# A change to a kernel

A Trainium2 kernel in raw Bass. Each change is traced through the code before it is run; then its result is given, and at the end why.

## The inputs

From the reference program:

~~~python
kernel_name = 'mk_vit_tower_postln_d2_tok_img256_r4_8ef08d'
~~~

The reference program's inputs, by name, type and shape:

~~~text
x: float32 [64, 1, 84, 84]
L0_tok_W: float32 [7, 64]
L0_tok_b: float32 [64]
L0_attn_Q: float32 [64, 64]
L0_attn_K: float32 [64, 64]
L0_attn_V: float32 [64, 64]
L0_ffn_Wr: float32 [64, 8]
L0_ffn_br: float32 [8]
L0_ffn_W1: float32 [8, 64, 64]
L0_ffn_b1: float32 [8, 64]
L0_ffn_g1: float32 [8, 64]
L0_ffn_be1: float32 [8, 64]
L0_ffn_m1: float32 [8, 64]
L0_ffn_v1: float32 [8, 64]
L0_ffn_W2: float32 [8, 64, 64]
L0_ffn_b2: float32 [8, 64]
L0_ffn_g2: float32 [8, 64]
L0_ffn_be2: float32 [8, 64]
L0_ffn_m2: float32 [8, 64]
L0_ffn_v2: float32 [8, 64]
L0_ffn_Wo: float32 [8, 64, 64]
L0_ffn_bo: float32 [8, 64]
L1_attn_E: float32 [64, 256]
L1_attn_Dx: float32 [256, 64]
L1_attn_Dy: float32 [256, 64]
L1_ffn_W_gat: float32 [64, 16]
L1_ffn_att_src: float32 [4, 4]
L1_ffn_att_dst: float32 [4, 4]
L1_ffn_b_gat: float32 [16]
L1_ffn_ln_gamma: float32 [16]
L1_ffn_ln_beta: float32 [16]
L1_ffn_W1: float32 [4, 64, 128]
L1_ffn_b1: float32 [4, 128]
L1_ffn_W2: float32 [4, 128, 64]
L1_ffn_b2: float32 [4, 64]
L1_ffn_edge_index: int32 [2, 262144]
~~~

## The kernel

This version passes the check below. Parts that the changes do not touch are left out, as marked.

~~~python
from contextlib import ExitStack
import numpy as np
import concourse.bass as bass
from concourse import mybir
ALU = mybir.AluOpType
ACT = mybir.ActivationFunctionType
F32 = mybir.dt.float32
BF16 = mybir.dt.bfloat16
I32 = mybir.dt.int32
AX_X = mybir.AxisListType.X
B, IMG = 64, 84
T, D = 64, 64
NTOK = B * T
P = 128
# ... lines 15 to 33 left out
RUN = 2
# ... lines 35 to 38 left out
SORTED = 256
SHIFT = SORTED.bit_length() - 1
RB = SORTED // 16
EARLY_SORT = 14
ALWAYS = 10
ASKED = ((10,), (11, 12), (13, 14, 15))
SENT = 16 * ALWAYS
# ... lines 46 to 81 left out
def shape_constants():
# ... lines 83 to 96 left out
    return {
# ... lines 98 to 103 left out
        "c_later": np.triu(np.ones((P, P), np.float32), 1),
# ... lines 105 to 111 left out
    def then(self, ins):
        self.mark(ins)
        self.wait()
# ... lines 115 to 120 left out
    def mark(self, ins):
        ins.then_inc(self.sem, 1)
        self.n += 1
        return self.n
# ... lines 125 to 128 left out
    st = ExitStack()
    st.sb = lambda name, shape, dt=F32: st.enter_context(nc.sbuf_tensor(name, shape, dt))
    st.sem = lambda name: new_semaphore(nc, G, name)
    return st
def new_semaphore(nc, G, name):
    G.semaphores.append(nc.alloc_semaphore(name=name))
# ... lines 135 to 139 left out
    G.semaphores = []
LG = 4
LC = NC // LG
class LayerNorm:
# ... lines 144 to 154 left out
    def vector(self, dve):
        self.add_squares(dve)
        self.sum_ready_for_act(dve)
        self.scale(dve)
# ... lines 159 to 168 left out
    def scale(self, dve):
# ... lines 170 to 181 left out
    def root(self, act, eps):
        act.wait_ge(self.sum_ready, 1)
        act.activation(self.std[:, :], self.sum[:, :], ACT.Sqrt, bias=eps, scale=1.0 / D).then_inc(self.std_ready, 1)
# ... lines 185 to 187 left out
def centre(dve, own, x, total, shape):
    own.then(dve.tensor_reduce(total, x, AX_X, ALU.add))
    own.then(dve.scalar_tensor_tensor(out=x, in0=total.unsqueeze(len(shape) - 1).to_broadcast(shape), scalar=-1.0 / D,
# ... lines 191 to 195 left out
class ToFeatures:
    def __init__(self, st, name, src, dst, ready, bank0=0):
# ... lines 198 to 203 left out
    def tensor(self, pe, G):
        for g in range(NG):
            pe.wait_ge(self.ready, g + 1)
            for i in range(CPT):
                c = g * GC + 2 * i
                ins = pe.transpose(self.bank(G, g)[:, i * P:(i + 1) * P],
                                   self.src[:, c:c + 2, :].rearrange("p c d -> p (c d)"), G.ident[:, :])
# ... lines 211 to 224 left out
def tokens_and_counts(nc, G, A):
    with stage(nc, G) as st:
# ... lines 227 to 236 left out
        W = SPREAD // 2
        hot = [st.sb(f"dst_one_hot{u}", [P, W // RUN, P, RUN], BF16) for u in range(2)]
        spare = hot[1][:, :, :, :].rearrange("p b v i -> p (b v i)")
# ... lines 240 to 242 left out
        zero = st.sb("zero_weights", [P, P], BF16)
# ... lines 244 to 275 left out
        with nc.Block() as block:
            @block.sync
            def _(sp):
# ... lines 279 to 285 left out
                sp.dma_start(G.ident[:, :], A["c_ident"]).then_inc(c_in, 16)
            @block.scalar
            def _(act):
# ... lines 289 to 309 left out
                def signs_of(q):
# ... lines 311 to 313 left out
                    for k in range(SIGNS):
                        ins = act.activation(hot[q % 2][:, :, 64 + HOTS + k, :], x, ACT.Sign, bias=edge[:, k:k + 1])
# ... lines 316 to 337 left out
            def _(pe):
# ... lines 339 to 352 left out
                def embed(j):
                    if j == 7:
                        pe.wait_ge(h_act, 1)
                    for v in range(NOP):
                        y = Y[:, v, :, :].rearrange("w (r u b) i -> w u r (b i)", u=2, b=2)
                        for u in range(2):
                            ins = pe.matmul(G.bank[1 + j % 7][rows_of(u), 0:NTOK // 16], Wj[:, j * NOP + v, :],
                                            y[:, u, :, :], start=(v == 0), stop=(v == NOP - 1),
                                            skip_group_check=True)
                    ins.then_inc(h_mm, 1)
                def count(u):
                    for e in range(0, W, PAIR):
                        b, i = e // RUN, e % RUN
                        ins = pe.matmul(G.bank[0][:, 0:P], hot[u][:, b, 0:64, i:i + PAIR],
                                        hot[u][:, b, 64:P, i:i + PAIR], start=False, stop=True,
                                        skip_group_check=True)
# ... lines 369 to 372 left out
                pe.matmul(G.bank[0][:, 0:P], zero[:, :], zero[:, :], start=True, stop=True)
                pe.wait_ge(hot_s, 1)
                pe.wait_ge(signs_s, 1)
                count(0)
                for j in range(4, 8):
                    embed(j)
                for q in range(1, NS):
                    pe.wait_ge(hot_s, q + 1)
                    pe.wait_ge(signs_s, q + 1)
                    count(q % 2)
# ... lines 383 to 389 left out
            def _(dve):
                o = Steps(dve, own)
                dve.memset(zero[:, :], 0.0).then_inc(zero_s, 1)
# ... lines 393 to 422 left out
                def one_hots(q):
                    for half_of, at, values in ((hi, 0, 64), (lo, 64, HOTS)):
                        x = half_of[:, q * W:(q + 1) * W].rearrange("p (b i) -> p b i", i=RUN)
                        for v in range(values):
                            ins = dve.tensor_scalar(hot[q % 2][:, :, at + v, :], x, float(v), None, ALU.is_equal)
# ... lines 428 to 476 left out
def scatter_last_batch(G, A, pool, scat, rounds):
    m, n = rounds_to_scatter(G, pool)
    for j in rounds:
        with pool.If(m - n * RB > j - RB):
            scatter_round(G, A, pool, j, scat)
def wait_for_scatter(G, pool, scat, rounds):
    m, n = rounds_to_scatter(G, pool)
    for j in rounds:
        with pool.If(m - n * RB > j - RB):
            if j == rounds[-1]:
                pool.wait_ge(scat, 256 * len(rounds))
            else:
                with pool.If(m - n * RB < j + 2 - RB):
                    pool.wait_ge(scat, 256 * (j - rounds[0] + 1))
class Experts0Weights:
    def __init__(self, st):
# ... lines 493 to 503 left out
        self.scale = st.sb("e0_a2_diagonal", [P, NPAIR, P])
        self.bias = st.sb("e0_b2_by_expert", [P, NPAIR, EXP0])
        self.ones = st.sb("e0_ones", [P, P])
# ... lines 507 to 533 left out
    def constants(self, dve):
        dve.memset(self.eps[:, :], BN_EPS).then_inc(self.var_s, 1)
        o = self.steps = Steps(dve, self.own)
        o.mark(dve.memset(self.ones[:, :], 1.0))
        o.mark(dve.memset(self.bias[:, :, :], 0.0))
        dve.wait_ge(self.loaded, 192)
        centre(dve, o, self.Wo[:, :, :, :].rearrange("p u q d -> p (u q) d"),
               self.Wo_sum[:, :, :].rearrange("p u q -> p (u q)"), [P, 2 * NPAIR, D])
        centre(dve, o, self.bo[:, :].unsqueeze(1), self.bo_sum[:, :], [EXP0, 1, D])
    def fold(self, dve, ident):
        o = self.steps
        dve.wait_ge(self.std_s, 2)
        for i in "12":
            x = {n: self.par[n + i][:, :] if i == "1" else self.par[n + i][:, :, :].rearrange("p u q -> p (u q)")
                 for n in ("b", "g", "be", "m", "A", "B", "t")}
            o.then(dve.reciprocal(x["A"], x["t"]))
            o.then(dve.tensor_tensor(x["A"], x["A"], x["g"], ALU.mult))
            o.then(dve.tensor_tensor(x["B"], x["b"], x["m"], ALU.subtract))
            o.then(dve.tensor_tensor(x["B"], x["B"], x["A"], ALU.mult))
            o.then(dve.tensor_tensor(x["B"], x["B"], x["be"], ALU.add))
        o.mark(dve.tensor_scalar(self.par["low2"][:, :, :], self.par["B2"][:, :, :], -1.0, None, ALU.mult))
        for q in range(NPAIR):
            o.mark(dve.tensor_scalar(self.scale[:, q, :], ident[:, :], self.par["A2"][:, 0, q:q + 1], None, ALU.mult))
            for e in range(2):
                o.mark(dve.tensor_copy(self.bias[rows_of(e), q, 2 * q + e:2 * q + e + 1],
                                       self.par["B2"][rows_of(e), 0, q:q + 1]))
        o.wait()
def attention0_sort_and_experts0(nc, G, A):
    w = G.e0
    with stage(nc, G) as st:
        Qw = st.sb("q_w", [D, D])
        Kw = st.sb("k_w", [D, D])
        IV = st.sb("ident_v", [P, 2 * D])
        IVs = st.sb("ident_v_sum", [P, 2])
        iv_s = st.sem("ident_v_centred")
        GT = st.sb("g_t", [P, D])
        Z = st.sb("z_then_h1", [P, NTOK // 2])
        SE = st.sb("scores_and_probs_t_then_h2w", [P, 2 * NC * P])
        S = SE[:, 0:NC * P].rearrange("p (c t) -> p c t", t=P)
        ET = SE[:, NC * P:2 * NC * P].rearrange("p (c t) -> p c t", t=P)
        HVP = st.sb("h_and_v_then_places", [P, NC * 2 * D])
        HV = HVP[:, :].rearrange("p (c f) -> p c f", f=2 * D)
        other = st.sb("other_image", [P, P])
        nmax = st.sb("neg_max", [P, NC])
        rmax = st.sb("row_max", [P, NC])
        rsum = st.sb("row_sum", [P, NC])
        rinv = st.sb("row_inv", [P, NC])
        R = st.sb("rows_sum", [P, NC, D])
        par_in = st.sem("attn0_params_in")
        g_mm = st.sem("g_mm")
        g_kept = st.sem("g_kept")
        z_mm, z_act, hv_mm, hv_act = st.sem("z_mm"), st.sem("z_kept"), st.sem("hv_mm"), st.sem("hv_kept")
        s_mm, s_max, s_neg, s_exp = st.sem("scores_mm"), st.sem("scores_max"), st.sem("scores_neg"), st.sem("probs")
        t_mm, t_act = st.sem("probs_turned"), st.sem("probs_t_kept")
        ao_mm = st.sem("attn_out_mm")
        own_a = st.sem("attn0_dve_steps")
        half_of_s = SE[:, 0:NC * D].rearrange("p (c d) -> p c d", d=D)
        ln0 = LayerNorm(st, "ln0", R, G.tm, half_of_s)
        tf0 = ToFeatures(st, "ln0_turn", G.tm, G.hT, ln0.normed)
        iota = G.iota[:, 0:P]
        later = st.sb("later", [P, P], BF16)
# ... lines 595 to 601 stand in the diff
        full_i = st.sb("bin_raw_i", [P, SORTED], I32)
        bin_i = st.sb("bin_i", [P, SORTED], I32)
        hi_i = st.sb("key_high_i", [P, SORTED], I32)
        lo_i = st.sb("key_low_i", [P, SORTED], I32)
        pad = st.sb("pad_f", [P, SORTED])
        pad_i = st.sb("pad_i", [P, SORTED], I32)
        bin_f = st.sb("bin_f", [P, SORTED])
        bin_b = st.sb("bin_twice_bf16", [P, SORTED, 2], BF16)
        cont = st.sb("same_bin_as_before", [P, SORTED])
        pos = st.sb("place_in_run", [P, SORTED])
        rank = st.sb("rank_f", [P, SORTED])
        hi_f, lo_f = st.sb("key_high_f", [P, SORTED]), st.sb("key_low_f", [P, SORTED])
        rank_i = st.sb("rank_i", [P, SORTED], I32)
        hot = G.hot
        tmax = st.sb("bin_max", [P, 1])
        tmx = st.sb("bin_max_all", [P, 1])
        p_i = st.sb("parts_i", [P, 1], I32)
        r_f = st.sb("rounds_f", [P, 1])
        r_g = st.sb("groups_f", [P, 1])
        asked = st.sb("asked_f", [P, NCH])
        over = st.sb("more_than_sent", [P, 2])
        iota_s, c_in, none_s, none_in = st.sem("iota_s"), st.sem("later_in"), st.sem("empty_ready"), st.sem("emptied")
        tri_s, own0, own, hot_s = (st.sem("triangles"), st.sem("sort_dve_setup"), st.sem("sort_dve_steps"),
                                   st.sem("bin_one_hots"))
        rank_mm, read_s, sum_mm = st.sem("rank_mm"), st.sem("ranks_read"), st.sem("totals_mm")
        idx_s, scat, free = st.sem("slot_index_ready"), st.sem("slots_written"), st.sem("slot_buffers_free")
        asked_s = st.sem("scatter_rounds_ready")
        cnt_s, cmax_s, seen = st.sem("bin_counted"), st.sem("bin_max_ready"), st.sem("slot_index_seen")
        seen_dve, scat_last = st.sem("sort_dve_seen"), st.sem("slots_written_last")
        PER = 512
        cand, both = G.keys[:, 0:CAND], G.keys[:, :]
        feat = st.sb("e0_feat", [P, 2, T])
        gate = st.sb("e0_gate", [P, EXP0])
        gm = st.sb("e0_gate_max", [P, 1])
        gs = st.sb("e0_gate_sum", [P, 1])
        gi = st.sb("e0_gate_inv", [P, 1])
        gT = st.sb("e0_gate_t", [EXP0, P])
        bo2 = st.sb("e0_bo_and_b2", [EXP0, D])
        H1 = Z[:, :].rearrange("p (a u t) -> p a u t", a=2, u=2)
        H2w = SE[:, :].rearrange("p (a u q t) -> p a u q t", a=2, u=2, q=NPAIR)
        place = HVP[:, 0:6 * TILE].bitcast(BF16).rearrange("p (a t r) -> p a t r", a=SEND_BUFS, t=SEND)
        RT = HVP[:, 6 * TILE:7 * TILE]
        wrep = HVP[:, 7 * TILE:8 * TILE].rearrange("p (u q f) -> p u q f", u=2, q=NPAIR)
        keyed = st.sb("rank_prod_then_keyed", [P, SEND_BUFS, 2, SEND, P], BF16)
        prod = keyed[:, 0, :, :, :].rearrange("p k t b -> p (k t b)").bitcast(F32).rearrange("p (t b) -> p t b", b=P)
        later_f = keyed[:, 1, 0, 0:2, :].rearrange("p t b -> p (t b)").bitcast(F32)
        bias_kept = st.sb("e0_bias", [P, D])
        sent_low = st.sb("sent_low", [P, SENT_RANKS])
        mean_sq = st.sb("mean_square_of_ln1", [P, NC])
        own_e = st.sem("e0_dve_steps")
        feat_s, log_mm, neg_s, exp_s = st.sem("e0_feat_s"), st.sem("e0_log_mm"), st.sem("e0_neg"), st.sem("e0_exp")
        gate_s, gT_mm, gT_s, rep_mm = (st.sem("e0_gate_s"), st.sem("e0_gt_mm"), st.sem("e0_gt_s"), st.sem("e0_rep_mm"))
        a2_mm, w2_s, bo_mm, bo_s, bias_mm, tm_s = (st.sem("e0_a2_rows"), st.sem("e0_w2_scaled"), st.sem("e0_bo_mm"),
                                                  st.sem("e0_bo_kept"), st.sem("e0_bias_mm"), st.sem("e0_tokens_biased"))
        l1_mm, l1_s, l2_mm, gw_s, o_mm, o_s = (st.sem("e0_l1_mm"), st.sem("e0_l1_relu"), st.sem("e0_l2_mm"),
                                               st.sem("e0_gated"), st.sem("e0_out_mm"), st.sem("e0_out_kept"))
        folded, kept_s = st.sem("e0_weights_folded"), st.sem("e0_bias_kept")
        rt_mm, rt_s = st.sem("e0_out_by_feature_mm"), st.sem("e0_out_by_feature_kept")
        made_s, sent_s = st.sem("places_made"), st.sem("places_sent")
        ln1 = LayerNorm(st, "ln1", R, G.tm, half_of_s)
        tf1 = ToFeatures(st, "ln1_turn", G.tm, G.hT, ln1.normed)
        N = NG * NPAIR
        LOOKED, MADE = ALWAYS, SENT // SEND
        out_bank = (6, 7, 2, 3)
# ... lines 666 to 672 stand in the diff
        def full_batches(eng):
            return eng.value_load(G.full_batches[0:1, 0:1], min_val=0, max_val=EW // SORTED - 1)
        with nc.Block() as block:
            @block.gpsimd
            def _(pool):
                pool.iota(G.iota[:, :], [[1, SENT_RANKS]], base=0, channel_multiplier=0,
                          allow_small_or_imprecise_dtypes=True).then_inc(iota_s, 1)
                pool.wait_ge(none_in, 16)
                early = full_batches(pool)
                with pool.If(early > 0):
                    with pool.Fori(0, early) as b:
                        pool.wait_ge(idx_s, b + 1)
                        pool.sem_inc(seen, 1)
                        for j in range(RB):
                            scatter_round(G, A, pool, j, scat)
                        pool.wait_ge(scat, b * (16 * SORTED) + 16 * SORTED)
                        pool.sem_inc(free, 1)
                pool.wait_ge(cnt_s, 1)
                pool.partition_all_reduce(tmx[:, :], tmax[:, :], P, bass.bass_isa.ReduceOp.max).then_inc(cmax_s, 1)
                pool.wait_ge(asked_s, 1)
                scatter_last_batch(G, A, pool, scat_last, range(0, RB))
                wait_for_scatter(G, pool, scat_last, range(0, RB))
            @block.sync
            def _(sp):
                sp.dma_start(Qw[:, :], A["L0_attn_Q"]).then_inc(par_in, 16)
                sp.dma_start(Kw[:, :], A["L0_attn_K"]).then_inc(par_in, 16)
                for u in range(2):
                    sp.dma_start(IV[rows_of(u), 0:D], A["c_ident"][0:D, 0:D]).then_inc(par_in, 16)
                    sp.dma_start(IV[rows_of(u), D:2 * D], A["L0_attn_VT"]).then_inc(par_in, 16)
                sp.dma_start(other[:, :], A["c_other"]).then_inc(par_in, 16)
                sp.dma_start(later_f[:, :], A["c_later"]).then_inc(c_in, 16)
                w.load(A, sp)
                sp.wait_ge(none_s, 1)
                sp.dma_start(A["slots"].rearrange("(p s) o -> p (s o)", p=P)[:, 0:PART], none[:, :]).then_inc(none_in, 16)
                sp.wait_ge(none_in, 16)
            @block.tensor
            def _(pe):
                def layer1(n):
                    g, q = n // NPAIR, n % NPAIR
                    if n >= 2:
                        pe.wait_ge(l1_s, 2 * (n - 1))
                    for u in range(2):
                        r = rows_of(u)
                        pe.matmul(G.bank[2 * (n % 2) + u][:, :], w.W1[r, q, :], G.hT[r, g * TILE:(g + 1) * TILE],
                                  start=True, stop=True).then_inc(l1_mm, 1)
                def layer2(n):
                    q = n % NPAIR
                    if n == 0:
                        pe.wait_ge(w2_s, 1)
                    else:
                        pe.wait_ge(gw_s, 2 * n)
                    for u in range(2):
                        pe.wait_ge(l1_s, 2 * n + u + 1)
                        for e in range(2):
                            ins = pe.matmul(G.bank[4 + u][rows_of(e ^ u), :], w.W2[rows_of(e), q, :],
                                            H1[rows_of(e), n % 2, u, :], start=True, stop=True, skip_group_check=True)
                        ins.then_inc(l2_mm, 1)
# ... lines 730 to 736 stand in the diff
                        for k in range(2):
                            ins = pe.matmul(sent[:, k * SENT_RANKS:(k + 1) * SENT_RANKS], keyed[:, q % SEND_BUFS, k, i, :],
                                            place[:, q % SEND_BUFS, i, :], start=False, stop=(t == SENT - 1),
                                            skip_group_check=True)
                    ins.then_inc(sent_s, 1)
                def out(g):
                    pe.wait_ge(gw_s, 2 * NPAIR * (g + 1))
                    if g >= 1:
                        pe.wait_ge(o_s, g)
                    for q in range(NPAIR):
                        for u in range(2):
                            ins = pe.matmul(G.bank[6][rows_of(u), :], w.Wo[:, u, q, :], H2w[:, g % 2, u, q, :],
                                            start=(q == 0), stop=(q == NPAIR - 1), skip_group_check=True)
                    ins.then_inc(rt_mm, 1)
                def to_tokens(g):
                    pe.wait_ge(rt_s, g + 1)
                    for i in range(CPT):
                        ins = pe.transpose(G.bank[6][:, i * P:(i + 1) * P], RT[:, i * P:(i + 1) * P], G.ident[:, :])
                    ins.then_inc(o_mm, 1)
                def add(weights, x, start=False):
                    return pe.matmul(count, weights, x, start=start, stop=True, skip_group_check=True)
                def count_round(j, b):
# ... lines 759 to 769 stand in the diff
                                    skip_group_check=True)
                ins.then_inc(g_mm, 1)
                pe.wait_ge(g_kept, 1)
                for g in range(NG):
                    for u in range(2):
                        r = rows_of(u)
                        ins = pe.matmul(G.bank[4 + g][r, :], GT[r, :], G.hT[r, g * TILE:(g + 1) * TILE],
                                        start=True, stop=True, skip_group_check=True)
                    ins.then_inc(z_mm, 1)
                for g in range(NG):
                    pe.wait_ge(z_act, NG if g >= 2 else g + 1)
                    for i in range(CPT):
                        c = slice((g * CPT + i) * P, (g * CPT + i + 1) * P)
                        for u in range(2):
                            r = rows_of(u)
                            ins = pe.matmul(G.bank[2 * g + u][:, i * P:(i + 1) * P], Z[r, c], G.hT[r, c],
                                            start=True, stop=True)
                    ins.then_inc(s_mm, 1)
                pe.wait_ge(iv_s, 2)
                for g in range(NG):
                    pe.wait_ge(s_max, (g + 1) * GC)
                    for i in range(CPT):
                        c = slice((g * CPT + i) * P, (g * CPT + i + 1) * P)
                        for u in range(2):
                            r = rows_of(u)
                            ins = pe.matmul(G.bank[2 * g + u][:, i * P:(i + 1) * P], G.hT[r, c], IV[r, :],
                                            start=True, stop=True)
                    ins.then_inc(hv_mm, 1)
                for k in range(NT):
                    pe.wait_ge(s_exp, (k + 1) * CPT)
                    if k >= 6:
                        pe.wait_ge(t_act, k - 5)
                    else:
                        pe.wait_ge(hv_act, 2 * (k // 2) + 2)
                    for i in range(CPT):
                        ins = pe.transpose(G.bank[k % 6][:, i * P:(i + 1) * P], S[:, k * CPT + i, :], G.ident[:, :])
                    ins.then_inc(t_mm, 1)
                pe.wait_ge(hv_act, NT)
                for k in range(4):
                    pe.wait_ge(t_act, 2 * k + 2)
                    for i in range(8):
                        c = 8 * k + i
                        ins = pe.matmul(G.bank[out_bank[k]][:, i * D:(i + 1) * D], ET[:, c, :], HV[:, c, D:2 * D],
                                        start=True, stop=True)
                    ins.then_inc(ao_mm, 1)
                pe.wait_ge(ln0.x_ready, 2)
                pe.wait_ge(tri_s, 2)
                pe.matmul(G.bank[7][:, 0:2 * P], zero, zeros[:, :], start=True, stop=True)
                early = full_batches(pe)
                with pe.If(early > 0):
# ... lines 820 to 831 stand in the diff
                        ins = pe.matmul(a2_rows[rows_of(e), q * D:(q + 1) * D], w.ones[rows_of(e), 0:D],
                                        w.scale[rows_of(e), q, rows_of(e)], start=True, stop=True, skip_group_check=True)
                ins.then_inc(a2_mm, 1)
                for q in range(NPAIR):
                    pe.matmul(bo_b2, w.bias[:, q, :], w.Wo[:, 0, q, :], start=(q == 0), stop=False)
                pe.matmul(bo_b2, G.ident[0:EXP0, 0:EXP0], w.bo[:, :], start=False, stop=True).then_inc(bo_mm, 1)
                tf0.tensor(pe, G)
                tf0.wait_group(pe, 0)
                tf0.wait_group(pe, 1)
                layer1(0)
                tf0.wait(pe)
                layer1(1)
                pe.wait_ge(feat_s, 1)
                pe.matmul(logits, feat[:, :, :].rearrange("d r f -> d (r f)"), w.Wr[:, :], start=True, stop=False)
                pe.matmul(logits, w.ones[0:1, :], w.br[:, :], start=False, stop=True).then_inc(log_mm, 1)
                pe.wait_ge(gate_s, 1)
                pe.wait_ge(bo_s, 1)
                pe.transpose(gates_t, gate[:, :], G.ident[:, :]).then_inc(gT_mm, 1)
                pe.wait_ge(w2_s, 1)
                pe.wait_ge(gT_s, 1)
                for u in range(2):
                    for q in range(NPAIR):
                        ins = pe.matmul(gate_rows[:, (u * NPAIR + q) * T:(u * NPAIR + q + 1) * T], w.pick[:, u, q, :],
                                        gT[:, 0:T], start=True, stop=True)
                ins.then_inc(rep_mm, 1)
                pe.matmul(bias, gT[:, :], bo2[:, :], start=True, stop=True).then_inc(bias_mm, 1)
                m, n = batch_rounds(G, pe)
                for j in range(ALWAYS):
                    count_round(j, early)
                for js in ASKED:
# ... lines 862 to 873 stand in the diff
                        layer1(n)
                    if n >= 1:
                        layer2(n - 1)
                    if n >= 5 and n % NPAIR == 1:
                        out(n // NPAIR - 1)
                    if n >= 5 and n % NPAIR == 2:
                        to_tokens(n // NPAIR - 1)
                    if n >= LOOKED + 4:
                        send(n - LOOKED - 4)
                out(NG - 1)
                send(N - LOOKED - 3)
                to_tokens(NG - 1)
                for q in range(N - LOOKED - 2, MADE):
                    send(q)
                tf1.tensor(pe, G)
            @block.scalar
            def _(act):
                def relu1(n):
                    for u in range(2):
                        act.wait_ge(l1_mm, 2 * n + u + 1)
                        if n >= 2:
                            act.wait_ge(l2_mm, 2 * (n - 1))
                        q = n % NPAIR
                        act.activation(H1[:, n % 2, u, :], G.bank[2 * (n % 2) + u][:, :], ACT.Relu,
                                       bias=w.par["B1"][:, q:q + 1], scale=w.par["A1"][:, q:q + 1]).then_inc(l1_s, 1)
                def keep_out(g):
                    act.wait_ge(rt_mm, g + 1)
                    act.copy(RT[:, :], G.bank[6][:, :]).then_inc(rt_s, 1)
                act.wait_ge(g_mm, 1)
                act.copy(GT[:, :], G.bank[0][:, 0:D]).then_inc(g_kept, 1)
                for g in range(NG):
                    act.wait_ge(z_mm, g + 1)
                    act.copy(Z[:, g * TILE:(g + 1) * TILE], G.bank[4 + g][:, :]).then_inc(z_act, 1)
                for g in range(NG):
                    act.wait_ge(hv_mm, g + 1)
                    for u in range(2):
                        act.copy(HV[:, chunks_of(g, u), :],
                                 G.bank[2 * g + u][:, :].rearrange("p (c f) -> p c f", f=P)).then_inc(hv_act, 1)
                    act.wait_ge(s_neg, g + 1)
                    for c in range(g * GC, (g + 1) * GC):
                        act.activation(S[:, c, :], S[:, c, :], ACT.Exp, bias=nmax[:, c:c + 1],
                                       accum_out=rsum[:, c:c + 1]).then_inc(s_exp, 1)
                for k in range(NT):
                    act.wait_ge(t_mm, k + 1)
                    act.copy(ET[:, k * CPT:(k + 1) * CPT, :], G.bank[k % 6][:, :]).then_inc(t_act, 1)
                w.roots(act)
                ln0.scalar(act, G.ln_eps[:, 0:1])
                tf0.scalar(act, G)
                relu1(0)
                relu1(1)
                act.wait_ge(neg_s, 1)
                act.activation(gate[:, :], logits, ACT.Exp, bias=gm[:, 0:1], accum_out=gs[:, 0:1]).then_inc(exp_s, 1)
                for n in range(2, N):
                    relu1(n)
                    if n >= 5 and n % NPAIR == 1:
# ... lines 929 to 933 left out
            def _(dve):
                dve.memset(none[:, :], -1.0).then_inc(none_s, 1)
                dve.memset(ones[:, :], 1.0)
                dve.memset(zeros[:, :], 0.0).then_inc(tri_s, 1)
# ... lines 938 to 940 left out
                dve.tensor_scalar(upto[:, :], later_f[:, :], -1.0, 1.0, ALU.mult, ALU.add).then_inc(tri_s, 1)
# ... lines 942 to 946 left out
                early = full_batches(dve)
# ... lines 948 to 952 left out
                def rounds_of(o, b, work):
                    for j in range(ALWAYS):
                        work(j)
                    asked_rounds(o, b, work)
                def asked_rounds(o, b, work):
                    o.wait()
                    dve.sem_inc(seen_dve, 1)
                    for js in ASKED:
                        at, j = o.n, js[0]
                        with dve.If(m - b * RB > j):
                            for i in js:
# ... lines 964 to 966 left out
                        with dve.If(m - b * RB < j + 1):
                            dve.wait_ge(o.sem, o.base + at)
                            dve.sem_inc(o.sem, o.n - at)
                def sort_batch(o, b):
# ... lines 971 to 981 left out
                    for is_wide, keys in ((0, cand), (1, both)):
                        at = o.n
                        with dve.If(wide > 0) if is_wide else dve.If(wide < 1):
                            rounds_of(o, b, sort_round(keys))
                        with dve.If(wide < 1) if is_wide else dve.If(wide > 0):
# ... lines 987 to 996 left out
                    dve.sem_inc(seen_dve, 1)
                def one_hots(o, j):
                    c = slice(16 * j, 16 * j + 16)
                    o.then(dve.tensor_tensor(
                        hot[:, c, :].rearrange("p t (b i) -> p t b i", i=2),
                        iota.rearrange("p (b i) -> p b i", i=2).unsqueeze(1).to_broadcast([P, 16, P // 2, 2]),
                        bin_b[:, c, :].unsqueeze(2).to_broadcast([P, 16, P // 2, 2]), ALU.is_equal))
                    dve.sem_inc(hot_s, 1)
                def asked_one_hots(o, b):
                    dve.sem_inc(seen_dve, 1)
                    for js in ASKED:
                        here = o.n
                        with dve.If(m - b * RB > js[0]):
                            for j in js:
                                one_hots(o, j)
                            dve.sem_inc(seen_dve, 1)
                        with dve.If(m - b * RB < js[0] + 1):
                            dve.wait_ge(own, o.base + here)
                            dve.sem_inc(own, len(js))
                            dve.sem_inc(hot_s, len(js))
                    o.wait()
                def parts_of_keys(o):
                    o.mark(dve.tensor_copy(pad_i[:, :], pad[:, :]))
                    o.mark(dve.tensor_scalar(bin_i[:, :], full_i[:, :], P - 1, BIN_BITS, ALU.bitwise_and,
                                             ALU.logical_shift_left))
                    o.mark(dve.tensor_scalar(hi_i[:, :], k_i[:, :], KEY_SET - 1, KEY_LOW, ALU.bitwise_and,
                                             ALU.logical_shift_right))
                    o.mark(dve.tensor_scalar(lo_i[:, :], k_i[:, :], (1 << KEY_LOW) - 1, None, ALU.bitwise_and))
                    o.mark(dve.tensor_tensor(cont[:, 1:SORTED], bin_f[:, 1:SORTED], bin_f[:, 0:SORTED - 1],
                                             ALU.is_equal))
                    o.then(dve.tensor_scalar(k_i[:, :], k_i[:, :], KEY_SET - 1, KEY_SET, ALU.bitwise_and,
                                             ALU.bitwise_or))
                    o.mark(dve.tensor_copy(hi_f[:, :], hi_i[:, :]))
                    o.mark(dve.tensor_copy(lo_f[:, :], lo_i[:, :]))
                    o.mark(dve.tensor_scalar(pad_i[:, :], pad_i[:, :], BIN_BITS + 8, None, ALU.logical_shift_left))
                    o.then(dve.tensor_tensor_scan(pos[:, :], cont[:, :], cont[:, :], 0.0, ALU.mult, ALU.add))
                    o.mark(dve.tensor_scalar(G.key_high[:, :, :], twice(hi_f), 1.0, None, ALU.add))
                    o.mark(dve.tensor_scalar(G.key_low[:, :, :], twice(lo_f), -float(1 << KEY_LOW - 1), None, ALU.add))
                    o.then(dve.tensor_tensor(bin_i[:, :], bin_i[:, :], pad_i[:, :], ALU.bitwise_or))
                def ranks_counted(o, b):
                    o.then(dve.tensor_copy(G.slot_key[:, :], k_i[:, :]))
                    dve.wait_ge(rank_mm, b + 1)
                    dve.sem_inc(seen_dve, 1)
                def look_up(o, j):
                    o.wait()
                    for t in range(16):
                        c = 16 * j + t
                        o.mark(dve.tensor_tensor_reduce(out=prod[:, t, :], in0=count, in1=hot[:, c, :], scale=1.0,
                                                        scalar=0.0, op0=ALU.mult, op1=ALU.add,
                                                        accum_out=rank[:, c:c + 1]))
                def ranks(o):
                    o.wait()
                    dve.sem_inc(read_s, 1)
                    o.then(dve.tensor_tensor(rank[:, :], rank[:, :], pos[:, :], ALU.add))
                    o.mark(dve.tensor_copy(G.rank[:, :, :], twice(rank)))
                    o.then(dve.tensor_copy(rank_i[:, :], rank[:, :]))
# ... lines 1053 to 1063 stand in the diff
                    f.then(dve.tensor_scalar(tmax[:, :], tmx[:, :], float(PART), 1.0, ALU.min, ALU.max))
                    f.mark(dve.tensor_scalar(over[:, 0:1], r_f[:, :], float(ALWAYS), None, ALU.is_gt))
                    f.mark(dve.tensor_scalar(over[:, 1:2], tmx[:, :], float(SENT_RANKS), None, ALU.is_gt))
                    f.then(dve.tensor_scalar(tmax[:, :], tmax[:, :], 15.0, None, ALU.add))
                    f.then(dve.tensor_copy(p_i[:, :], tmax[:, :]))
                    f.then(dve.tensor_scalar(G.groups[:, :], p_i[:, :], 4, None, ALU.logical_shift_right))
                    f.then(dve.tensor_copy(r_g[:, :], G.groups[:, :]))
                    for j in range(NCH):
                        f.mark(dve.tensor_scalar(asked[:, j:j + 1], r_g[:, :], float(-(CW // 16) * j), float(CW // 16),
                                                 ALU.add, ALU.min))
                    f.wait()
                    f.then(dve.tensor_scalar(asked[:, :], asked[:, :], 256.0, 16.0, ALU.mult, ALU.max))
                    f.then(dve.tensor_copy(G.asked[:, :], asked[:, :]))
                    f.then(dve.tensor_scalar(tmx[:, :], tmx[:, :], 1.0, None, ALU.max))
                    f.then(dve.tensor_scalar(tmx[:, :], tmx[:, :], 1.0 / PART, 0.5 - 0.5 / PART, ALU.mult, ALU.add))
                    f.then(dve.tensor_copy(p_i[:, :], tmx[:, :]))
                    f.mark(dve.tensor_copy(G.passes[:, :], p_i[:, :]))
                    f.then(dve.tensor_copy(tmx[:, :], p_i[:, :]))
                    f.then(dve.tensor_scalar(tmx[:, :], tmx[:, :], 1.0, None, ALU.subtract))
                    f.then(dve.tensor_copy(G.earlier[:, :], tmx[:, :]))
                    f.then(dve.tensor_tensor(over[:, 0:1], over[:, 0:1], over[:, 1:2], ALU.max))
                    f.then(dve.tensor_tensor(r_f[:, :], r_f[:, :], over[:, 0:1], ALU.mult))
                    f.then(dve.tensor_copy(G.scatter_rounds[:, :], r_f[:, :]))
                    dve.sem_inc(asked_s, 1)
                def make(q):
                    if q >= SEND_BUFS:
                        dve.wait_ge(sent_s, q - SEND_BUFS + 1)
                    c, r = slice(q * SEND, (q + 1) * SEND), q % SEND_BUFS
                    def twos(x, n):
                        return x[:, c, :].unsqueeze(2).to_broadcast([P, SEND, n // 2, 2])
                    dve.tensor_tensor(place[:, r, :, :].rearrange("p t (b i) -> p t b i", i=2),
                                      G.iota[:, :].rearrange("p (b i) -> p b i", i=2).unsqueeze(1)
                                      .to_broadcast([P, SEND, SENT_RANKS // 2, 2]), twos(G.rank, SENT_RANKS), ALU.is_equal)
                    for k, key in enumerate((G.key_high, G.key_low)):
                        ins = dve.tensor_tensor(keyed[:, r, k, :, :].rearrange("p t (b i) -> p t b i", i=2),
                                                G.hot[:, c, :].rearrange("p t (b i) -> p t b i", i=2), twos(key, P),
                                                ALU.mult)
                    ins.then_inc(made_s, 1)
                def gated(n, u):
                    g, q = n // NPAIR, n % NPAIR
                    dve.wait_ge(l2_mm, 2 * n + u + 1)
                    dve.scalar_tensor_tensor(
                        out=H2w[:, g % 2, u, q, :].rearrange("p (b f) -> p b f", f=T),
                        in0=G.bank[4 + u][:, :].rearrange("p (b f) -> p b f", f=T), scalar=w.par["low2"][:, u, q:q + 1],
                        in1=wrep[:, u, q, :].unsqueeze(1).to_broadcast([P, TILE // T, T]), op0=ALU.max, op1=ALU.mult
                        ).then_inc(gw_s, 1)
                def residual(g):
                    dve.wait_ge(o_mm, g + 1)
                    c = slice(g * GC, (g + 1) * GC)
                    dve.tensor_tensor(R[:, c, :], G.bank[6][:, :].rearrange("p (c d) -> p c d", d=D),
                                      G.tm[:, c, :], ALU.add).then_inc(o_s, 1)
                    dve.wait_ge(o_s, g + 1)
                    dve.sem_inc(ln1.x_ready, 1)
                for g in range(NG):
                    dve.wait_ge(s_mm, g + 1)
                    for i in range(GC):
                        c = g * GC + i
                        ins = dve.tensor_tensor_reduce(out=S[:, c, :],
                                                       in0=G.bank[2 * g + i % 2][:, i // 2 * P:(i // 2 + 1) * P],
                                                       in1=other[:, :], scale=1.0, scalar=-3e38, op0=ALU.add,
                                                       op1=ALU.max, accum_out=rmax[:, c:c + 1])
# ... lines 1125 to 1130 left out
                w.fold(dve, G.ident)
# ... lines 1132 to 1140 left out
                with dve.If(early > 0):
                    with dve.Fori(0, early) as b:
                        o = Steps(dve, own, b * PER)
                        bins(o)
                        for j in range(RB):
# ... lines 1146 to 1149 left out
                        for j in range(RB):
# ... lines 1151 to 1153 left out
                        dve.wait_ge(sum_mm, b + 1)
                        dve.wait_ge(free, b + 1)
                        o.close(PER)
                o = Steps(dve, own, early * PER)
# ... lines 1158 to 1162 left out
                ln0.scale(dve)
# ... lines 1164 to 1191 left out
                for j in range(8, ALWAYS):
                    one_hots(o, j)
                asked_one_hots(o, early)
                parts_of_keys(o)
                ranks_counted(o, early)
                f = Steps(dve, cnt_s, 0)
                for n_e in range(N):
# ... lines 1199 to 1205 left out
                    if n_e == LOOKED:
                        asked_rounds(o, early, lambda j: look_up(o, j))
# ... lines 1208 to 1231 left out
                e.then(dve.tensor_copy(sent_low[:, :], sent[:, SENT_RANKS:2 * SENT_RANKS]))
                e.then(dve.scalar_tensor_tensor(out=G.raw[:, 0:SENT_RANKS], in0=sent[:, 0:SENT_RANKS],
# ... lines 1234 to 1243 left out
def sort_list(G, dve, o, rounds, seen=None):
# ... lines 1245 to 1259 left out
def attention1(nc, G, A):
    with stage(nc, G) as st:
# ... lines 1262 to 1267 left out
        CH = [NC, P]
# ... lines 1269 to 1274 left out
        total = st.sb("step_total", CH)
# ... lines 1276 to 1282 left out
        u_mm, u_s, sum_mm = st.sem("u_mm"), st.sem("u_relu"), st.sem("sum_mm")
# ... lines 1284 to 1290 left out
        G.table_out = st.sem("table_out")
# ... lines 1292 to 1305 left out
        with nc.Block() as block:
# ... lines 1307 to 1326 left out
            def _(pe):
# ... lines 1328 to 1347 left out
                sums(NG - 1).then_inc(sum_mm, 1)
                pe.wait_ge(rate_s, 1)
                def spread(k):
                    for i in range(CPT):
                        c = k * CPT + i
                        ins = pe.matmul(G.bank[2 * (k % 2) + i // 2][:, (i % 2) * 2 * P:(i % 2 + 1) * 2 * P],
                                        G.ident[0:NC, c:c + 1].to_broadcast([NC, P]),
# ... lines 1355 to 1425 left out
            def _(dve):
# ... lines 1427 to 1450 left out
                dve.wait_ge(sum_mm, 1)
# ... lines 1452 to 1462 left out
                o.mark(dve.tensor_copy(by_image(total, 0, 1), by_image(u, 0, 1)))
                o.mark(dve.tensor_tensor(by_image(total, 1, T), by_image(grown, 0, T - 1), by_image(u, 1, T),
                                         ALU.add))
                o.wait()
                o.then(dve.tensor_scalar(total[:, :], total[:, :], L1_EPS, None, ALU.max))
                o.then(dve.reciprocal(rates[:, 0, :], total[:, :]))
# ... lines 1469 to 1522 left out
                lnw.scale(dve)
# ... lines 1524 to 1533 left out
def graph_fill(nc, G, A):
    with stage(nc, G) as st:
# ... lines 1536 to 1546 left out
        with nc.Block() as block:
            @block.gpsimd
            def _(pool):
# ... lines 1550 to 1552 left out
                with pool.If(n > 1):
# ... lines 1554 to 1563 left out
            def _(dve):
# ... lines 1565 to 1572 left out
                with dve.If(n > 1):
                    with dve.Fori(0, (n - 1) * per) as i:
                        r = Steps(dve, own, i * PER + start)
                        r.then(dve.tensor_scalar(full[:, :], slot[:, :], G.n_bin[:, 0:1], None, ALU.is_lt))
# ... lines 1577 to 1585 left out
def graph_and_experts(nc, G, A):
    with stage(nc, G) as st:
        sb, sem = st.sb, st.sem
# ... lines 1589 to 1630 left out
        before = sb("expert_before", [P, 16])
# ... lines 1632 to 1668 left out
        with nc.Block() as block:
            @block.sync
            def _(sp):
# ... lines 1672 to 1683 left out
                with sp.Fori(0, n) as k:
                    with sp.If(k > 0):
# ... lines 1686 to 1699 left out
            def _(pool):
# ... lines 1701 to 1706 left out
                with pool.Fori(0, n) as k:
                    pool.wait_ge(list_ready, k + 1)
                    pool.sem_inc(seen, 1)
                    for g in range(fold):
                        with pool.If(m + k * fold > g):
# ... lines 1712 to 1715 left out
                        if g % per_chunk == 0 and g > 0:
                            with pool.If(m + k * fold < g + 1):
# ... lines 1718 to 1759 left out
            def _(act):
# ... lines 1761 to 1775 left out
                def gate(g):
# ... lines 1777 to 1780 left out
                    act.activation(s3[:, c], s2[:, c], ACT.Sqrt, bias=G.ln_eps[:, 0:1], scale=1.0 / 16).then_inc(std_b, 1)
# ... lines 1782 to 1786 left out
                def root(g):
                    act.wait_ge(sum_s, g + 1)
                    act.activation(ln_std[:, half(g)], ln_sum[:, half(g)], ACT.Sqrt, bias=G.ln_eps[:, 0:1], scale=1.0 / D
# ... lines 1790 to 1793 left out
                with act.If(last > 0):
# ... lines 1795 to 1903 left out
            def rows_of_chunk(dve, f, k, j, count):
# ... lines 1905 to 1907 left out
                dve.wait_ge(gat[j], k * (16 * CW) + count)
# ... lines 1909 to 1991 left out
            def _(dve):
# ... lines 1993 to 2012 left out
                with dve.If(last > 0):
# ... lines 2014 to 2052 left out
def program(nc, A):
# ... lines 2054 to 2056 left out
    G = Shared()
    with stage(nc, G) as st:
        G.bank = [st.enter_context(nc.psum_tensor(f"bank{i}", [P, TILE], F32)) for i in range(8)]
        G.hT = st.sb("h_features", [P, NTOK // 2])
        G.ident = st.sb("ident", [P, P])
        G.ln_eps = st.sb("ln_eps", [P, 1])
        G.rounds = st.sb("sort_rounds", [P, 1], I32)
        G.wide = st.sb("keys_are_left", [P, 1], I32)
        G.batches = st.sb("sort_batches", [P, 1], I32)
        G.full_batches = st.sb("sort_batches_but_last", [P, 1], I32)
        G.slot_key = st.sb("slot_key", [P, SORTED])
        G.slot_idx = st.sb("slot_index", [P, SORTED], I32)
        G.scatter_rounds = st.sb("scatter_rounds", [P, 1], I32)
        G.passes = st.sb("graph_passes", [P, 1], I32)
        G.asked = st.sb("rows_asked", [P, NCH], I32)
        G.earlier = st.sb("graph_passes_but_last", [P, 1], I32)
        G.groups = st.sb("first_groups", [P, 1], I32)
        G.n_bin = st.sb("n_bin", [P, 1])
        G.n_far = st.sb("n_far", [P, NC])
        G.mean_sq = st.sb("mean_square_of_tokens", [P, NC])
        G.keys = st.sb("edge_keys_then_tokens", [P, CAND + EW])
        G.tm = G.keys[:, 0:NC * D].rearrange("p (c d) -> p c d", d=D)
        tokens_and_counts(nc, G, A)
        G.raw = st.sb("list_raw", [P, PART])
        G.sorted = st.sb("list_sorted", [P, PART])
        G.key_i = st.sb("list_key_i", [P, PART], I32)
        G.place_i = st.sb("list_place_i", [P, PART], I32)
        G.src_i = st.sb("list_src_i", [P, PART], I32)
        with stage(nc, G) as early:
            G.iota = early.sb("ranks_iota", [P, SENT_RANKS], BF16)
            G.rank, G.key_high, G.key_low = (early.sb(n + "_twice", [P, SORTED, 2], BF16)
                                             for n in ("rank", "key_high", "key_low"))
            G.hot = early.sb("bin_one_hot", [P, SORTED, P], BF16)
            G.e0 = Experts0Weights(early)
            attention0_sort_and_experts0(nc, G, A)
        fresh_semaphores(nc, G)
        G.gathered = st.sb("gathered", [P, PART, ROW])
        G.tab = st.sb("node_rows_own", [P, NC, ROW])
        attention1(nc, G, A)
        graph_fill(nc, G, A)
        G.far = st.sb("far_row", [P, ROW])
        G.xo = st.sb("expert_out", [P, NC, EXP1 * D])
# ... lines 2099 to 2131 left out
~~~

## The check

Each version is built for the chip and then run in the instruction-level simulator with its race detector on. The run must end, and the outputs must be finite and agree with the reference within bounds. A version can fail by a data race, a semaphore race, a deadlock, NaN or inf, wrong values, a read of memory that it has not written, or a refusal by the build. The simulator fills memory that was never written with NaN and refuses most reads of bytes that still belong to an earlier tile.

## Change 1, to the kernel above

~~~diff
--- before.py
+++ after.py
@@ -595,7 +595,7 @@
         upto = st.sb("upto", [P, P], BF16)
         zeros = st.sb("zeros_bf", [P, 2 * P], BF16)
         zero = zeros[:, 0:P]
-        ones = st.sb("ones_bf", [P, P], BF16)
+        ones = st.sb("ones_bf", [P, 1], BF16)
         none = st.sb("empty_slots", [P, PART])
         sk = st.sb("sorted_keys", [P, SORTED])
         k_i = st.sb("key_i", [P, SORTED], I32)
@@ -666,7 +666,7 @@
         a2_rows, logits, bias = G.bank[5][:, 0:NPAIR * D], G.bank[4][:, 0:EXP0], G.bank[5][:, 256:256 + D]
         gates_t, bo_b2, gate_rows = G.bank[4][0:EXP0, P:2 * P], G.bank[6][0:EXP0, 0:D], G.bank[6][:, :]
         sent = G.bank[7][:, 0:2 * SENT_RANKS]
-        count, total = G.bank[7][:, 0:P], G.bank[7][:, P:2 * P]
+        count, total = G.bank[7][:, 0:P], G.bank[7][:, P:P + 1]
         assert 2 * SENT_RANKS == 3 * P and SENT_RANKS == PART
         def twice(x):
             return x[:, :].unsqueeze(2).to_broadcast([P, SORTED, 2])
@@ -730,7 +730,7 @@
                 def send(q):
                     pe.wait_ge(made_s, q + 1)
                     if q == 0:
-                        pe.matmul(sent, zero[:, :], G.hot[:, 0:3, :].rearrange("p t b -> p (t b)"), start=True, stop=False,
+                        pe.matmul(sent, zero, G.hot[:, 0:3, :].rearrange("p t b -> p (t b)"), start=True, stop=False,
                                   skip_group_check=True)
                     for i in range(SEND):
                         t = q * SEND + i
@@ -759,11 +759,7 @@
                     pe.wait_ge(hot_s, b * RB + (j + 1))
                     for t in range(16 * j, 16 * j + 16):
                         add(later[:, :], hot[:, t, :])
-                def total_rounds(js):
-                    for t in range(16 * js[0], 16 * js[-1] + 16):
-                        pe.matmul(total, ones[:, :], hot[:, t, :], start=False, stop=True, skip_group_check=True)
-                def nothing_more():
-                    return pe.matmul(total, zero[:, :], zero[:, :], start=False, stop=True, skip_group_check=True)
+                        pe.matmul(total, hot[:, t, :], ones[:, 0:1], start=False, stop=True, skip_group_check=True)
                 pe.wait_ge(par_in, 112)
                 for u in range(2):
                     ins = pe.matmul(G.bank[0][rows_of(u), 0:D], Qw[:, :], Kw[:, :], start=True, stop=True,
@@ -820,12 +816,11 @@
                     with pe.Fori(0, early) as b:
                         for j in range(RB):
                             count_round(j, b)
-                        add(zero[:, :], zero[:, :]).then_inc(rank_mm, 1)
-                        total_rounds(range(RB))
+                        add(zero, zero).then_inc(rank_mm, 1)
                         pe.wait_ge(read_s, b + 1)
                         for t in range(SORTED):
                             add(upto[:, :], hot[:, t, :])
-                        nothing_more().then_inc(sum_mm, 1)
+                        add(zero, zero).then_inc(sum_mm, 1)
                 pe.wait_ge(folded, 1)
                 for q in range(NPAIR):
                     for e in range(2):
@@ -862,12 +857,7 @@
                     with pe.If(m - early * RB > js[0]):
                         for j in js:
                             count_round(j, early)
-                add(zero[:, :], zero[:, :]).then_inc(rank_mm, 1)
-                total_rounds(range(ALWAYS))
-                for js in ASKED:
-                    with pe.If(m - early * RB > js[0]):
-                        total_rounds(js)
-                nothing_more().then_inc(sum_mm, 1)
+                add(zero, zero).then_inc(rank_mm, 1)
                 pe.wait_ge(kept_s, 1)
                 for n in range(N + 1):
                     if 2 <= n < N:
@@ -1053,11 +1043,8 @@
                     o.then(dve.tensor_tensor(G.slot_idx[:, :], rank_i[:, :], bin_i[:, :], ALU.bitwise_or))
                     dve.sem_inc(idx_s, 1)
                 def largest_bin(f):
-                    dve.wait_ge(sum_mm, n)
-                    dve.tensor_tensor_reduce(out=prod[:, 0, :], in0=total, in1=G.ident[:, :], scale=1.0, scalar=0.0,
-                                             op0=ALU.mult, op1=ALU.add, accum_out=G.n_bin[:, 0:1]).then_inc(tri_s, 1)
-                    dve.wait_ge(tri_s, 3)
-                    f.then(dve.tensor_copy(tmax[:, :], G.n_bin[:, :]))
+                    f.mark(dve.tensor_copy(G.n_bin[:, :], total))
+                    f.then(dve.tensor_copy(tmax[:, :], total))
                 def sizes(f):
                     dve.wait_ge(cmax_s, 1)
                     f.mark(dve.tensor_copy(r_f[:, :], G.rounds[:, :]))
~~~

### Trace

1. The hunks, in order.
 - `ones` shrinks from `[P, P]` to `[P, 1]` bf16.
 - `total` shrinks from 128 columns to bank 7 column 128.
 - `send` writes `zero` for `zero[:, :]`.
 - `total_rounds` and `nothing_more` go. `count_round` gains a one-column matmul into `total`, with `hot[:, t, :]` stationary.
 - The early loop drops `total_rounds` and increments `sum_mm` from `add(zero, zero)`.
 - The last batch drops its total matmuls and its `sum_mm` increment.
 - `largest_bin` drops the wait on `sum_mm`, the diagonal reduce and the two `tri_s` lines. It now copies `total` to `G.n_bin` with `f.mark` and to `tmax` with `f.then`.

2. Value of the new total. Before, `ones.T @ hot[:, t, :]` put the bin counts along every row, and the multiply by `G.ident` took the diagonal, so partition p held bin p. Now `hot[:, t, :].T @ ones[:, 0:1]` has K=128, M=128, N=1 and puts the sum for bin p in partition p, column 128. For t=0, a middle t=80 and t=159 of the ten always rounds, each term is the same count of matches. The values agree, and the fp32 sums of zeros and ones are exact.

3. Does column 128 accumulate from zero? `pe.matmul(G.bank[7][:, 0:2 * P], zero, zeros[:, :], start=True, stop=True)` covers columns 0 to 255, so it writes zero there and sets their written-bits. The new matmuls have `start=False`, and the Trainium skill's PSUM page states that such a matmul adds where the bit is set. Neither `add(later...)` nor `add(upto...)` touches column 128. Each batch calls `count_round` once per round, so nothing is counted twice. The accumulation holds.

4. Operands of the new matmul. `hot` is bf16 with 128 contiguous columns per t, and `ones` is bf16 in SBUF. `dve.memset(ones[:, :], 1.0)` is followed on the same queue by the `zeros` memset that increments `tri_s`, and a later `tri_s` increment comes from `upto`. The tensor engine does `pe.wait_ge(tri_s, 2)` before any `count_round`, so `ones` has been written by then. The readiness of `hot` is covered by `pe.wait_ge(hot_s, b * RB + (j + 1))` directly before the loop. `zero = zeros[:, 0:P]` is already a view, so `zero` and `zero[:, :]` name the same bytes.

5. Does losing the `sum_mm` wait leave the read of `total` uncovered? For the last batch, the vector queue runs `ranks_counted(o, early)`, whose `dve.wait_ge(rank_mm, b + 1)` has b = early, before `f = Steps(dve, cnt_s, 0)` and before the loop that follows it. On the tensor queue all total matmuls of the always and asked rounds precede `add(zero, zero).then_inc(rank_mm, 1)`. The TensorE page gives program-order completion for matmuls, so `rank_mm` = early+1 covers them. A missing producer wait is therefore not the problem here.

6. `sum_mm` in the early loop. With early = 2, the tensor queue adds one after the `upto` matmuls of b=0 and another after b=1. The vector queue waits for 1 and then 2 through `dve.wait_ge(sum_mm, b + 1)`. No printed wait in this stage asks for the removed third increment, since `largest_bin` was the one that did. The semaphore counts still match.

7. Overwriting of `total`. `send(0)` opens with a `start=True` matmul over bank 7 columns 0 to 383, behind `pe.wait_ge(made_s, 1)`. The lines placing `make(0)` relative to `largest_bin` are left out. The `f.then` wait at least completes both copies before the vector queue moves on, as the old reduce's wait did.

8. The `f` semaphore. `Steps.mark` is `ins.then_inc(self.sem, 1)`, and `then` marks and then waits. `f` is built on `cnt_s` with base 0. Does some other engine count on a particular value of `cnt_s`? The Pool block has `pool.wait_ge(cnt_s, 1)` and then `pool.partition_all_reduce(tmx[:, :], tmax[:, :], P, ...)`, and no hunk alters it.

9. Old count by hand: the diagonal reduce incremented `tri_s` to 3, not `cnt_s`. The first operation on `f` was `f.then(dve.tensor_copy(tmax[:, :], G.n_bin[:, :]))`, so `cnt_s` = 1 meant `tmax` was written. New count: `f.mark(dve.tensor_copy(G.n_bin[:, :], total))` takes `cnt_s` to 1, and `f.then(dve.tensor_copy(tmax[:, :], total))` takes it to 2.

10. Could an earlier `f` operation shift this count? `sizes` begins with `dve.wait_ge(cmax_s, 1)`, which the Pool reduction releases only after `cnt_s` reaches 1. So `largest_bin` must supply the first increment, which is the `n_bin` copy's.

11. The consequence: on completion of the `n_bin` copy, Pool may start reading `tmax` while the vector engine has yet to write it with the second copy. No later wait on Pool lies between `cnt_s` = 1 and the reduction. Nothing on the vector queue makes the second copy wait for Pool, and nothing makes Pool wait for `cnt_s` = 2. The write of `tmax` and its read by Pool are unordered. Depending on timing Pool's read comes before or after the second copy's write, but the missing order is there on every schedule.

12. Afterwards, `sizes` reads `tmx` behind `cmax_s`, so a stale reduction would spread into the rounds and passes. The wait itself is met by one definite increment, so it is not a semaphore ambiguity.

13. Weighing: arithmetic, bits, operands and the `rank_mm` cover all hold. The shifted `cnt_s` count leaves the `tmax` copy on VectorE and the all-reduce on Pool unordered. The unordered pair is certain and the race detector should meet it. The forecast is a data race on `tmax`.

Verdict before the run: it fails with a data race (chance of passing: 4 in 100).

### Result

The version failed with a data race.

~~~text
RaceCondition: Single-core race (core 0)
READ(bin_max) without proper synchronization with prior op WRITE(bin_max) which is DVE instruction #1495, but this READ is only synchronized with DVE instructions through #1494.
Prior Instruction I-9363 : DVE TensorCopy out=[dt.float32@bin_max_set:[[1, 128], [1, 1]]] in=[dt.float32@bank7_set+128:[[512, 128], [1, 1]]]  update:S[bin_counted]++1
Current Instruction I-3329 :  PL PartitionAllReduce wait:S[bin_counted]>=1 out=[dt.float32@bin_max_all_set:[[1, 128], [1, 1]]] in=[dt.float32@bin_max_set:[[1, 128], [1, 1]]] isa_opcode=240 verify=True op_name=PartitionAllReduce _channels=128 _reduce_op=ReduceOp.max  update:S[bin_max_ready]++1
~~~

## Trying a fix

Step 11 found this fault. `bin_counted` is `cnt_s` and `bin_max` is `tmax`: Pool's `wait:S[bin_counted]>=1` covers DVE through #1494, while the `TensorCopy` writing `tmax` is #1495. Pool must wait for 2, since `largest_bin` now increments twice.

~~~diff
--- before.py
+++ after.py
@@ -688,5 +688,5 @@
                         pool.wait_ge(scat, b * (16 * SORTED) + 16 * SORTED)
                         pool.sem_inc(free, 1)
-                pool.wait_ge(cnt_s, 1)
+                pool.wait_ge(cnt_s, 2)
                 pool.partition_all_reduce(tmx[:, :], tmax[:, :], P, bass.bass_isa.ReduceOp.max).then_inc(cmax_s, 1)
                 pool.wait_ge(asked_s, 1)
~~~

Both copies in `largest_bin` increment `cnt_s`, so a wait for 2 places the reduction after the write of `tmax`. The next increments, in `sizes`, stand behind `cmax_s`, so the count is definite and the wait can be met. The vector queue already waits for 2 in `f.then`, which also finishes both reads of `total`. The remaining risk is a left-out use of `cnt_s` or a fault hidden by the first. Chance of passing: 90 in 100.

The patched version passed the check.

The pass confirms that a wait for 2 orders Pool's reduction after the `tmax` write; the patched version was not run on a chip. The patch cures the fault and keeps the change whole. "Pool must wait for 2" holds only for this order of copies: writing `tmax` first in `largest_bin`, with the wait left at 1, would also order the read after the write. That the next increments come from `sizes` rests partly on left-out lines.

## Why change 1 failed

Where one engine's compute instructions carry the increments, a wait for a count covers those up to that count and that engine's earlier compute, not the instruction that brings the next one. The rule is in the code and the message. Before the change, the reduce that wrote `G.n_bin` incremented `tri_s`, so the first increment of `cnt_s` came from the `tmax` copy.

A chip would be exposed too: the Trainium skill's architecture overview says engines run in parallel, ordered only by semaphores, and calls unsynchronised access a real hazard. Pool could reduce stale bytes; not run.

The trace in hindsight. The forecast was right. Steps 8 to 11 decided it, and the message names the same write, read and semaphore. Step 10 rests partly on left-out lines for the call order; the message agrees with it. Step 7 left open when `make(0)` runs; the patched version keeps the total matmuls and the dropped `sum_mm` wait and passed, so the simulator found no fault there. The column total and the `rank_mm` cover of steps 2 to 5 are likewise in that passing version.

To carry over. When a change adds an increment to a semaphore that another engine waits on by value, or puts one ahead of an existing increment, recount which instruction now supplies that value and whether the wait still covers every access that the waiter must follow.
